# A change to a kernel

A Trainium2 kernel in raw Bass. Each change is traced through the code before it is run; then its result is given, and at the end why.

## The inputs

From the reference program:

~~~python
kernel_name = 'mk_adj_resnorm_d1_adj_r2_d5c88d'
_drawn_inputs = setup_inputs
def setup_inputs(seed: int=0):
    np.random.seed(seed)
    _w = jnp.asarray
    def _rec_inputs():
        import jax
        import jax.numpy as jnp
        _gk = jax.random.key(seed)
        x = -0.0005207 + 1.001 * jax.random.normal(jax.random.fold_in(_gk, 1), (2048, 256), jnp.float32)
        _a = jax.random.bernoulli(jax.random.fold_in(_gk, 2), 0.00390625, (2048, 2048))
        _a = jnp.logical_or(_a, jnp.swapaxes(_a, -1, -2))
        _a = jnp.logical_or(_a, jnp.eye(2048, dtype=bool))
        adj = _a.astype(jnp.int32)
        return (x, adj)
    x, adj = _rec_inputs()
    def _L0_gnn_setup():
        import jax, jax.numpy as jnp
        import numpy as np
        N = 2048
        STATE_DIM = 256
        OUTPUT_DIM = 256
        N_STEPS = 5
        W_STD = 0.02
        def _lin_params(key, out_dim, in_dim):
            W = jax.random.normal(key, (out_dim, in_dim), dtype=jnp.float32) * W_STD
            b = jnp.zeros((out_dim,), dtype=jnp.float32)
            return (W, b)
        key = jax.random.key(seed)
        ks = jax.random.split(key, 10)
        prop_state = jax.random.normal(ks[0], (N, STATE_DIM), dtype=jnp.float32)
        A = jax.random.randint(ks[1], (N, N), 0, 2, dtype=jnp.int64)
        in_W, in_b = _lin_params(ks[2], STATE_DIM, STATE_DIM)
        out_W, out_b = _lin_params(ks[3], STATE_DIM, STATE_DIM)
        r_W, r_b = _lin_params(ks[4], STATE_DIM, 3 * STATE_DIM)
        z_W, z_b = _lin_params(ks[5], STATE_DIM, 3 * STATE_DIM)
        h_W, h_b = _lin_params(ks[6], STATE_DIM, 3 * STATE_DIM)
        o1_W, o1_b = _lin_params(ks[7], STATE_DIM, STATE_DIM)
        o2_W, o2_b = _lin_params(ks[8], OUTPUT_DIM, STATE_DIM)
        return {'prop_state': prop_state, 'A': A, 'in_W': in_W, 'in_b': in_b, 'out_W': out_W, 'out_b': out_b, 'r_W': r_W, 'r_b': r_b, 'z_W': z_W, 'z_b': z_b, 'h_W': h_W, 'h_b': h_b, 'o1_W': o1_W, 'o1_b': o1_b, 'o2_W': o2_W, 'o2_b': o2_b}
    _L0_gnn_all = _L0_gnn_setup()
    _L0_gnn_in = {k: v for k, v in _L0_gnn_all.items() if k in ('in_W', 'in_b', 'out_W', 'out_b', 'r_W', 'r_b', 'z_W', 'z_b', 'h_W', 'h_b', 'o1_W', 'o1_b', 'o2_W', 'o2_b')}
    del _L0_gnn_all
    return {'x': x, 'adj': adj, 'L0_gnn_in_W': _L0_gnn_in['in_W'], 'L0_gnn_in_b': _L0_gnn_in['in_b'], 'L0_gnn_out_W': _L0_gnn_in['out_W'], 'L0_gnn_out_b': _L0_gnn_in['out_b'], 'L0_gnn_r_W': _L0_gnn_in['r_W'], 'L0_gnn_r_b': _L0_gnn_in['r_b'], 'L0_gnn_z_W': _L0_gnn_in['z_W'], 'L0_gnn_z_b': _L0_gnn_in['z_b'], 'L0_gnn_h_W': _L0_gnn_in['h_W'], 'L0_gnn_h_b': _L0_gnn_in['h_b'], 'L0_gnn_o1_W': _L0_gnn_in['o1_W'], 'L0_gnn_o1_b': _L0_gnn_in['o1_b'], 'L0_gnn_o2_W': _L0_gnn_in['o2_W'], 'L0_gnn_o2_b': _L0_gnn_in['o2_b']}
def setup_inputs(seed=0):
    import zlib
    import numpy as np
    out = dict(_drawn_inputs(seed))
    spreads = {'L0_gnn_in_b': (0.0, 0.298),
     'L0_gnn_out_b': (0.0, 0.1),
     'L0_gnn_r_b': (0.0, 2.0),
     'L0_gnn_z_b': (0.0, 2.0),
     'L0_gnn_h_b': (0.0, 0.8),
     'L0_gnn_o1_b': (0.0, 0.1),
     'L0_gnn_o2_b': (0.0, 0.1)}
    factors = {'L0_gnn_r_W': 200.0}
    for name, (base, spread) in spreads.items():
        noise = np.random.default_rng([zlib.crc32(name.encode()), seed]).standard_normal(out[name].shape)
        drawn = base * np.exp(spread * noise) if base else spread * noise
        out[name] = jnp.asarray(drawn.astype(out[name].dtype))
    for name, factor in factors.items():
        out[name] = (out[name] * factor).astype(out[name].dtype)
    return out
~~~

## The kernel

This version passes the check below. Parts that the changes do not touch are left out, as marked.

~~~python
from contextlib import ExitStack
import concourse.bass as bass
from concourse import mybir
F32 = mybir.dt.float32
F32R = mybir.dt.float32r
I32 = mybir.dt.int32
U32 = mybir.dt.uint32
U16 = mybir.dt.uint16
U8 = mybir.dt.uint8
ALU = mybir.AluOpType
ACT = mybir.ActivationFunctionType
P = 128
CW = 512
# ... lines 14 to 16 left out
def wait(eng, sem, value):
    if not isinstance(value, int) or value > 0:
        eng.wait_ge(sem, value)
def fast_path(nc, block, flag, flag_ready, y_stored, x, adj, in_W, in_b, out_W, out_b, r_W, r_b, z_W, z_b, h_W, h_b,
              o1_W, o1_b, o2_W, o2_b, out):
    N, D = x.shape
    NB, NC, DB = N // P, N // CW, D // P
    BC = CW // P
    NG = 3
    R, Z, H = range(NG)
    HI, LO = range(2)
    NP = NB // 2
    RING, STAGES = 4, 3
    LEAD = RING
# ... lines 31 to 35 left out
    S_TWO, TWO = NC * DB, DB
# ... lines 37 to 56 left out
    with ExitStack() as ctx:
        def sb(name, shape, dt=F32):
            return ctx.enter_context(nc.sbuf_tensor(name, shape, dt))
        def sem(name):
            return ctx.enter_context(nc.semaphore(name))
        ident = sb("ident", [P, P])
# ... lines 63 to 66 left out
        stateT = sb("stateT", [P, DB, N])
        fold = sb("fold", [P, 2, DB, NG, D], F32R)
        own = sb("own", [P, 2, DB, NG, D], F32R)
        t_flat = sb("t_flat", [P, 2 * 3 * CW], F32R)
# ... lines 71 to 73 left out
        degree = sb("degree", [P, N], U16)
# ... lines 75 to 80 left out
        x_raw = work[:, :, :].rearrange("p a w -> p (a w)").rearrange("p (b d) -> p b d", d=D)
# ... lines 82 to 94 left out
        above = sb("above", [P, NC * NP])
        differ = sb("differ", [P, 2 * NC])
# ... lines 97 to 110 stand in the diff
        deg_scratch = res.rearrange("p c w -> p (c w)")[:, NR + 2 * D:NR + 4 * D]
        staged = [stage[:, n] for n in range(STAGES)]
        staged.append(a8[:, 0, NB // 2:, :].bitcast(I32).rearrange("p b w -> p (b w)").rearrange("p (j w) -> p j w", j=2))
        for h in range(2):
            staged.append(a8[:, 1, h * NB // 2:(h + 1) * NB // 2, :].bitcast(I32)
# ... lines 116 to 118 left out
        IN_RES = len(staged)
        staged += [res[:, c, :].bitcast(I32).rearrange("p (j w) -> p j w", j=2) for c in range(NC - 1)]
        AGAIN = [*range(STAGES), *range(IN_RES, len(staged))]
        def slot_of(q):
            late_q = q - len(staged)
# ... lines 124 to 129 stand in the diff
        FIRST_CHECK = (LAST - 1) * (NC - 1) * 2 * DB
        flat_stage = stage[:, :, :, :].rearrange("p s a w -> p (s a w)")
# ... lines 132 to 137 left out
        SQ, NQ = 32, P // 32
# ... lines 139 to 146 left out
        bank = [ctx.enter_context(nc.psum_tensor(f"bank{i}", [P, CW], F32)) for i in range(8)]
        SQ, NQ = 32, P // 32
# ... lines 149 to 156 left out
        stage_loaded = [sem(f"f_stage_loaded{i}") for i in range(len(staged))]
        x_loaded = [sem(f"f_x_loaded{c}") for c in range(NC)]
# ... lines 159 to 161 left out
        r_loaded = [sem(f"f_r_loaded{k}") for k in range(NG)]
        w_loaded = [sem(f"f_w_loaded{g}") for g in range(1, NG)]
# ... lines 164 to 169 stand in the diff
        deg_part_ready = sem("f_deg_part_ready")
        degree_done = sem("f_degree_done")
# ... lines 172 to 181 left out
        x_turned = sem("f_x_turned")
        x_read = sem("f_x_read")
        prep_done = sem("f_prep_done")
        prep_hi = sem("f_prep_hi")
        prep_read = sem("f_prep_read")
        pair_stored = sem("f_pair_stored")
        pair_ready = sem("f_pair_ready")
# ... lines 189 to 203 left out
        turned = sem("f_turned")
# ... lines 205 to 207 left out
        o_stored = sem("f_o_stored")
# ... lines 209 to 236 left out
        y_dve = sem("f_y_dve")
# ... lines 238 to 251 stand in the diff
            return bank[(n + 8 - N_PREP % 8) % 8]
        out_v = out.rearrange("(b p) d -> p b d", p=P)
        x_v = x.rearrange("(b p) d -> p b d", p=P)
# ... lines 255 to 261 left out
        def _(sp):
            def turn_store(t, k):
                sp.wait_ge(turned, DB * (t * NC + k + 1))
                wait(sp, rows_loaded[k], 16 * NQ * NQ * t)
                sp.dma_start(turned_dram[k].rearrange("r a c m d -> (r a) (c m d)"),
                             turned_T.rearrange("p c b e d -> p (c b e d)")).then_inc(turn_stored[k], 16)
            def turn_move(t):
                k = NC - 1
                sp.wait_ge(turned, DB * NC * (t + 1))
                for n in range(NQ - 1):
                    for r in range(NQ):
                        sp.dma_start(rows[n * SQ:(n + 1) * SQ, LO, k * BC:(k + 1) * BC, :].bitcast(F32)
                                     .rearrange("a b (e r d) -> a (b e) r d", e=DB, r=NQ)[:, :, r, :],
                                     turned_T[r * SQ:(r + 1) * SQ, n].rearrange("p b e d -> p (b e) d")).then_inc(rows_loaded[k], 16)
            def turn_load(t, k):
                sp.wait_ge(turn_stored[k], 16 * (t + 1))
                if t == 0:
                    sp.wait_ge(pair_used, (NC - 1) * NP + 2 * (k + 1))
# ... lines 280 to 289 left out
            for k in range(2):
                sp.dma_start(gate_raw[R][:, :, k * D:(k + 1) * D], r_v[:, :, k * D:(k + 1) * D]).then_inc(r_loaded[k], 16)
            for n, (w, s) in enumerate(((in_W, in_loaded), (out_W, out_loaded))):
                sp.dma_start(lin_raw[:, n], w.rearrange("(b p) k -> p b k", p=P)).then_inc(s, 16)
# ... lines 294 to 317 stand in the diff
                        sp.wait_ge(x_plus, k + 1)
                        sp.dma_start(x_dram[:, k * BC:(k + 1) * BC, :], x_raw[:, k * BC:(k + 1) * BC, :]).then_inc(x_kept[k], 16)
                    if q == IN_RES - 1:
                        for n, b in ((R, r_b), (Z, z_b), (H, h_b), (NG, o1_b)):
                            sp.dma_start(bias[:, n], b.rearrange("(b p) -> p b", p=P), allow_slow_non_contiguous=True)\
                              .then_inc(b_loaded, 16)
                    if loads > 1:
                        before = slot if loads == 2 else q - len(AGAIN)
# ... lines 326 to 331 stand in the diff
            turn_store(0, 2)
            turn_load(0, 2)
            turn_move(0)
            for t in range(1, LAST):
# ... lines 336 to 339 left out
                if t == LAST - 1:
                    sp.wait_ge(squares_turned, NQ)
# ... lines 342 to 350 left out
            sp.dma_start(t_flat[:, 0:4 * DB * D].bitcast(F32), o_dram).then_inc(o_back, 16)
# ... lines 352 to 355 left out
            for a, b in zip(starts, starts[1:]):
                dve_blocks, pool_blocks = (sum(m < b for m in blocks) for blocks in (BY_DVE, BY_POOL))
                wait(sp, y_dve, dve_blocks)
                wait(sp, y_pool, pool_blocks)
# ... lines 360 to 362 left out
        def _(pool):
            nc.gpsimd.memset(ident[:, :], 0.0).then_inc(zeroed, 1)
# ... lines 365 to 377 left out
            def sum_bytes(c):
                pool.wait_ge(pair_stored, (c + 1) * NP)
                pool.wait_ge(pair_ready, IN_SUMS + 1)
                wait(pool, deg_part_ready, c)
                n = c * (len(TREE) - 1)
                for level, w in enumerate(TREE):
                    src = words[:, c, :] if level == 0 else deg_sum[:, :]
                    wait(pool, byte_sum, n)
                    add(deg_sum[:, 0:w], src[:, 0:w], src[:, w:2 * w], deg_summed if level == len(TREE) - 1 else byte_sum)
                    n += level < len(TREE) - 1
            def sum_blocks(side, some):
# ... lines 389 to 394 left out
                for n in some:
                    out_, u, v, op = steps[n]
                    if n >= 2:
                        pool.wait_ge(summed, 6 * side + n)
# ... lines 399 to 405 stand in the diff
                nc.gpsimd.tensor_tensor(xc, xc, o2_bb[:, :].unsqueeze(1).broadcast_to([P, BC, D]), ALU.add).then_inc(x_plus, 1)
# ... lines 407 to 409 left out
            pool.wait_ge(pair_ready, (NC - 1) * NP + 4)
            pool.wait_ge(pair_stored, (NC - 1) * NP + 4)
            sum_blocks(0, range(2))
            pool.wait_ge(state_new, 2 * TWO)
# ... lines 414 to 420 left out
            nc.gpsimd.tensor_tensor(hid_c[c % 2][LO][:, e, :], stateT[:, e, c * CW:(c + 1) * CW],
                                    hid_c[c % 2][HI][:, e, :].bitcast(F32), ALU.subtract).then_inc(hid_lo_pool, 1)
# ... lines 423 to 427 left out
        def _(pe):
# ... lines 429 to 432 left out
            def degrees(c):
                pe.wait_ge(deg_part_ready, c + 1)
                nc.tensor.matmul(t_bank[:, :], ones_r[:, :], deg_part[:, :], start=True, stop=True).then_inc(degree_done, 1)
            def multiply(c, p, d, tile, first, last, goes_on=False):
                for jj in range(2):
                    j = 2 * p + jj
                    for part in (HI, LO):
                        m = nc.tensor.matmul(u_bank[2 * (c % 2) + d][:, :], rows[:, part, j, d * P:(d + 1) * P], tile[:, jj, :],
                                             start=(first and jj == 0 and part == HI), stop=(last and jj == 1 and part == LO),
                                             skip_group_check=goes_on)
# ... lines 443 to 449 stand in the diff
                        pe.wait_ge(x_split, p // 2 + 1)
                    for d in range(DB):
                        last = multiply(c, p, d, ring[:, p % RING], p == 0, p == NP - 1)
                        if p == NP - 1 and d == 0:
# ... lines 454 to 462 left out
            def aggregate_pair(t, side):
                pe.wait_ge(u_lo, t * S_TWO + side * 2 * TWO)
                for n, (kind, p) in enumerate(ORDER):
                    tile = ring[:, n % RING]
                    if n in BY_ACT:
                        pe.wait_ge(pair_ready, groups(t, side, len(BY_ACT), S_PAIR + BY_ACT.index(n) + 1))
# ... lines 469 to 485 left out
                    else:
                        if side == 0:
                            pe.wait_ge(row_lo, row_count(t, (p // 2, p % 2)))
                        for d in range(DB):
# ... lines 490 to 492 left out
                            last = multiply(kind, p, d, tile, restart, p == NP - 1, kind == 0)
                            if p == NP - 1 and d == 0:
                                last.then_inc(agg_done, 1)
                    last.then_inc(pair_used, 1)
# ... lines 497 to 503 stand in the diff
                for s in range(2 * DB):
                    g, e = s // DB, s % DB
                    wait(pe, gate_read, t * S_GATE + c * GATE + s - 2)
# ... lines 507 to 512 left out
                    if s == 0:
                        pe.wait_ge(u_lo, t * S_TWO + (c + 1) * TWO)
# ... lines 515 to 517 left out
                for e in range(DB):
                    s = 2 * DB + e
                    wait(pe, gate_read, t * S_GATE + c * GATE + s - 2)
# ... lines 521 to 524 left out
                pe.wait_ge(rs_lo, t * S_TWO + (c + 1) * TWO)
                for e in range(DB):
                    own_part(g_bank[(2 * DB + e) % 3], H, e, rs_c, True).then_inc(gate_done, 1)
# ... lines 528 to 537 left out
            def step(t, first=False):
# ... lines 539 to 545 left out
                else:
                    for side in range(2):
                        aggregate_pair(t, side)
# ... lines 549 to 566 stand in the diff
                        def fold_product(k, m, first, last_one):
                            return nc.tensor.matmul(b_[:, k * D:(k + 1) * D], lin_raw[:, m // DB, m % DB, k * P:(k + 1) * P],
                                                    gate_T[g % 2][:, m, :], start=first, stop=last_one)
                        if g == R:
                            for _ in range(KEEP_WARM):
                                nc.tensor.matmul(bank[1][:, 0:P], ident[:, :], ones[:, :], start=True, stop=True)
                            for n_, loaded in enumerate((in_loaded, out_loaded)):
                                pe.wait_ge(prep_read, times_read((n_, g)))
# ... lines 575 to 578 left out
                        else:
                            for n_ in range(2):
                                pe.wait_ge(prep_read, times_read((n_, g)))
                            for k in range(DB):
# ... lines 583 to 593 stand in the diff
                        for k in range(DB):
                            for b in range(DB):
                                kk = first_block + k
                                last = nc.tensor.transpose(b_[:, (k * DB + b) * P:(k * DB + b + 1) * P],
                                                           raw[:, b, kk * P:(kk + 1) * P], ident[:, :])
# ... lines 599 to 603 left out
            def hidden(c):
                v = fin_c[c]
                for k in range(DB):
                    pe.wait_ge(fin_lo, c * DB + k + 1)
                    for e in range(DB):
                        if k == 0:
                            wait(pe, hid_act, (c - 1) * DB + e + 1)
# ... lines 611 to 614 left out
            def output(c):
# ... lines 616 to 623 left out
                for b in range(BC):
                    for k in range(DB):
                        last = three(out_bank[c][b // 2][:, b % 2 * D:(b % 2 + 1) * D],
                                     v[HI][:, k, b * P:(b + 1) * P], v[LO][:, k, b * P:(b + 1) * P],
                                     o_w[:, HI, 1, k, :], o_w[:, LO, 1, k, :], k == 0, k == DB - 1)
                    if b % 2 == 1:
                        last.then_inc(o_done, 1)
            pe.wait_ge(const_ready, 8)
            pe.wait_ge(ones_ready, 1)
# ... lines 633 to 639 stand in the diff
            for side in range(2):
                aggregate_pair(LAST, side)
# ... lines 642 to 652 left out
        def _(act):
            def high(out_, in_, s):
                nc.scalar.activation(out_, in_, ACT.Copy).then_inc(s, 1)
            def expand_staged(c, p):
                q = c * NP + p
                wait(act, pair_used, q + 1 - RING)
# ... lines 659 to 661 left out
            def cast(t, side, k):
# ... lines 663 to 668 left out
                if kind in (P6, P7, P3):
# ... lines 670 to 672 left out
                    nc.scalar.activation(ring[:, n % RING].rearrange("p j w -> p (j w)"), sums[:, 1 - side, m, h * 2 * CW:(h + 1) * 2 * CW],
                                         ACT.Identity, bias=minus[:, m // 2:m // 2 + 1]).then_inc(pair_ready, 1)
# ... lines 675 to 677 left out
            def copy_p1(t, side):
# ... lines 679 to 681 left out
                else:
                    act.wait_ge(u_lo, t * S_TWO + TWO)
                nc.scalar.activation(temp[0], u_bank[0][:, :], ACT.Copy).then_inc(p1_copied, 1)
            def u_source(c, d):
                return (u_bank[0][:, :], temp[0], gates[:, H, 0, :], gates[:, H, 1, :])[2 * (c % 2) + d]
            def split_u(t, c, d, first):
                if first and d == 0 or (c % 2, d) == (0, 0):
                    act.wait_ge(agg_done, t * NC + c + 1)
                elif first:
                    act.wait_ge(pair_used, (c + 1) * NP)
                else:
                    act.wait_ge(mixed, groups(t, c // 2, 6, C12 + 2 * (c % 2) + d - 1))
                wait(act, u_used, t * NC + c)
                high(u_c[:, HI, d, :], u_bank[2 * (c % 2) + d][:, :] if first else u_source(c, d), u_hi)
# ... lines 696 to 701 stand in the diff
                k = NC - 1
                act.wait_ge(turned, DB * NC * (t + 1))
                for n in range(NQ - 1, NQ):
                    for r in some:
                        act.dma_start(rows[n * SQ:(n + 1) * SQ, LO, k * BC:(k + 1) * BC, :].bitcast(F32)
                                      .rearrange("a b (e r d) -> a (b e) r d", e=DB, r=NQ)[:, :, r, :],
                                      turned_T[r * SQ:(r + 1) * SQ, n].rearrange("p b e d -> p (b e) d")).then_inc(rows_loaded[k], 16)
            def row_high(t, k, h):
                if k in ADDED:
                    act.wait_ge(t_raw, (t - 1) * 4 + ADDED.index(k) + 1)
                    if k == T2 and isinstance(t, int) and t == 1:
                        act.wait_ge(o_stored, 16)
# ... lines 714 to 718 left out
                elif k == "b11":
                    act.wait_ge(rows_loaded[0], 16 * NQ * NQ * t)
                    high(rows[:, HI, 0:BC, 0:P], rows[:, LO, 0:BC, 0:P].bitcast(F32), row_hi)
                else:
                    act.wait_ge(rows_loaded[k], 16 * NQ * NQ * t)
# ... lines 724 to 730 left out
            def rs_high(t, c, e):
                wait(act, gate_done, t * S_GATE + c * GATE)
                act.wait_ge(rs_ready, t * S_TWO + c * TWO + e + 1)
                high(rs_c[:, HI, e, :], tmp[:, e, :], rs_hi)
            def gate_chunk(t, c, first, last):
                if first and c < NC - 1:
                    degree_part(c)
                if first and c == 0:
                    act.wait_ge(b_loaded, 16 * (NG + 1))
                if c == NC - 1 or c == 1 and not first:
                    return gate_chunk_two(t, c, first, last)
                for s in range(GATE):
                    if (c, s) == (NC - 2, 2 * DB - 1) and not last:
                        row_high(t + 1, T1, 0)
                        row_high(t + 1, T2, 0)
# ... lines 746 to 751 stand in the diff
                        final_split(FINAL_AT[c, s])
# ... lines 753 to 764 left out
            def gate_chunk_two(t, c, first, last):
# ... lines 766 to 795 left out
                gate(t, c, 3)
# ... lines 797 to 805 stand in the diff
            def final_high(c, e):
                act.wait_ge(state_new, LAST * S_TWO + c * TWO + e + 1)
                high(fin_c[c][HI][:, e, :], stateT[:, e, c * CW:(c + 1) * CW], fin_hi)
# ... lines 809 to 811 left out
            def hidden_tanh(c, e):
                act.wait_ge(hid_done, c * DB + e + 1)
                nc.scalar.activation(stateT[:, e, c * CW:(c + 1) * CW], u_bank[e][:, :], ACT.Tanh,
                                     bias=bias[:, NG, e:e + 1]).then_inc(hid_act, 1)
            def hidden_high(c, e):
                act.wait_ge(hid_act, c * DB + e + 1)
                wait(act, o_done, (c - 1) * (BC // 2))
# ... lines 819 to 848 left out
            def step(t, first=False, last=False):
# ... lines 850 to 859 stand in the diff
                    for c in range(NC):
# ... lines 861 to 863 left out
                else:
                    for side in range(2):
                        aggregate_pair(t, side)
                        for c in range(2 * side, 2 * side + 2):
# ... lines 868 to 875 stand in the diff
                        if what == "x":
                            x_high(m)
                        elif what == "turned":
                            turned_x(m)
                        else:
                            expand_staged(0, m)
            def x_high(m):
                act.wait_ge(x_loaded[m], 16)
                high(rows[:, HI, m * BC:(m + 1) * BC, :], x_raw[:, m * BC:(m + 1) * BC, :], x_hi)
            def turned_x(m):
                act.wait_ge(x_turned, m + 1)
                nc.scalar.activation(stateT[:, m % DB, m // DB * CW:(m // DB + 1) * CW], bank[m][:, :], ACT.Copy)\
                  .then_inc(x_read, 1)
            prepare()
            step(0, first=True)
            with act.Fori(1, LAST) as t:
# ... lines 892 to 920 left out
        def _(dve):
            def low(out_, in_, hi_, s):
                nc.vector.tensor_tensor(out_, in_, hi_.bitcast(F32), ALU.subtract).then_inc(s, 1)
# ... lines 924 to 932 left out
            def mix(t, side, what):
# ... lines 934 to 943 left out
                    dve.wait_ge(p1_copied, groups(t, side, 1, 1))
# ... lines 945 to 950 stand in the diff
                    dve.wait_ge(rows_loaded[0], 16 * NQ * NQ * t)
                    if t == 1:
                        dve.wait_ge(deg_part_ready, NC)
                else:
                    if k == T2:
                        dve.wait_ge(rows_loaded[1], 16 * NQ * NQ * t)
# ... lines 957 to 961 left out
                raw = lambda b, d: rows[:, LO, b:b + BC, d * P:(d + 1) * P].bitcast(F32)
                first_, second = (s.rearrange("p (b d) -> p b d", b=BC) for s in temp)
                out_, a, b = {T1: (first_, raw(0, 1), raw(0, 0)), T2: (second, raw(BC, 1), first_),
                              T4: (first_, raw(BC, 0), second), T3: (second, second, raw(0, 0))}[k]
                nc.vector.tensor_tensor(out_, a, b, ALU.subtract).then_inc(t_raw, 1)
            def store_pair(c, p):
                q = c * NP + p
                slot, loads = slot_of(q)
# ... lines 970 to 975 stand in the diff
                nc.vector.tensor_scalar(a8[:, c, 2 * p:2 * p + 2, :], staged[slot].bitcast(U32), 1.0, 0.0,
                                        ALU.mult, ALU.max, accum_out=above[:, q:q + 1]).then_inc(pair_stored, 1)
            def pack(i):
# ... lines 979 to 987 left out
                wait(dve, packed, i)
# ... lines 989 to 994 left out
            def check(n):
                if n == 0:
                    dve.wait_ge(squares_moved, 16 * NQ * NQ)
                wait(dve, check_read, n)
# ... lines 999 to 1003 left out
            def split_u(t, c, d):
                dve.wait_ge(u_hi, t * S_TWO + c * TWO + d + 1)
                source = u_bank[2 * (c % 2) + d][:, :] if t == 0 or (c % 2, d) == (0, 0) else (temp[0], gates[:, H, 0, :], gates[:, H, 1, :])[2 * (c % 2) + d - 1]
                low(u_c[:, LO, d, :], source, u_c[:, HI, d, :], u_lo)
            def split_state(t, c, e):
                dve.wait_ge(st_hi, t * S_TWO + c * TWO + e + 1)
# ... lines 1010 to 1044 left out
            def rs(t, c, e):
# ... lines 1046 to 1048 left out
                if c == NC - 1 or c == 1 and t > 0:
                    dve.wait_ge(state_new, t * S_TWO + (c - 1) * TWO + e + 1)
                nc.vector.tensor_tensor(tmp[:, e, :], gates[:, R, e, :], stateT[:, e, c * CW:(c + 1) * CW],
                                        ALU.mult).then_inc(rs_ready, 1)
            def rs_low(t, c, e):
                dve.wait_ge(rs_hi, t * S_TWO + c * TWO + e + 1)
                low(rs_c[:, LO, e, :], tmp[:, e, :], rs_c[:, HI, e, :], rs_lo)
            def update(t, c, between=None, first_gate=None):
                old = [stateT[:, e, c * CW:(c + 1) * CW] for e in range(DB)]
                n = 2 * (t * S_TWO + c * TWO)
                for e in range(DB):
                    dve.wait_ge(gate_act, t * S_GATE + c * GATE + H * DB + e + 1)
                    nc.vector.tensor_tensor(tmp[:, e, :], gates[:, H, e, :], old[e], ALU.subtract).then_inc(chain, 1)
                if first_gate:
                    first_gate()
                for e in range(DB):
                    dve.wait_ge(chain, n + e + 1)
                    nc.vector.tensor_tensor(tmp[:, e, :], tmp[:, e, :], gates[:, Z, e, :], ALU.mult).then_inc(chain, 1)
# ... lines 1067 to 1071 left out
            def turn_state(t, k):
                n = 2 * (t * S_TWO + k * TWO)
                for e in range(DB):
                    dve.wait_ge(chain, n + 2 * DB)
                    dve.wait_ge(state_new, t * S_TWO + k * TWO + e + 1)
                    nc.vector.transpose(turned_T[:, :, :, e, :].rearrange("p c b d -> p b c d"),
                                        stateT[:, e, k * CW:(k + 1) * CW].rearrange("p (b c d) -> p b c d", b=BC, c=NQ)).then_inc(turned, 1)
            ROWS_AT = {(2, 2): [("add", T1), ("add", T2)], (2, 3): [("low", ROWS[0]), ("low", ROWS[1]), ("add", T4), ("add", T3)],
                       (3, 3): [("low", op) for op in ROWS[2:7]]}
            def gate_chunk(t, c, first, last):
# ... lines 1082 to 1086 left out
                def final(s):
                    if last and (c, s) == (NC - 1, 2):
                        split_hidden(1)
                    if last and (c, s) in FINAL_AT:
                        final_split(FINAL_AT[c, s])
# ... lines 1092 to 1097 stand in the diff
                        if what == "add":
                            t_add(t + 1, k)
                        else:
                            row_low(t + 1, *k)
                if first:
                    dve.wait_ge(degree_done, c + 1)
                    nc.vector.tensor_copy(degree[:, c * CW:(c + 1) * CW], t_bank[:, :]).then_inc(degree_read, 1)
# ... lines 1105 to 1163 left out
            def test_symmetry(t, n):
                i = (t - 1) * (NC - 1) * 2 * DB + n
# ... lines 1166 to 1171 stand in the diff
                elif 0 <= i - FIRST_CHECK < NPK * NC:
                    check(i - FIRST_CHECK)
# ... lines 1174 to 1215 left out
            def step(t, first=False, last=False):
# ... lines 1217 to 1224 stand in the diff
                    aggregate(t, 1)
# ... lines 1226 to 1229 left out
                else:
                    for side in range(2):
                        aggregate_pair(t, side)
                        for c in range(2 * side, 2 * side + 2):
                            gate_chunk(t, c, first, last)
                            if last and c == NPK - 1:
# ... lines 1236 to 1243 stand in the diff
                        dve.wait_ge(prep_done, n + 1)
                        nc.vector.tensor_copy(gate_T[g % 2][:, kind * DB:(kind + 1) * DB, :].rearrange("p k d -> p (k d)"),
                                              prep_bank(n)[:, :]).then_inc(prep_read, 1)
                    for what, m in DVE_AHEAD.get((kind, g), ()):
# ... lines 1248 to 1251 left out
            def x_low(m):
                dve.wait_ge(x_hi, m + 1)
                low(rows[:, LO, m * BC:(m + 1) * BC, :], x_raw[:, m * BC:(m + 1) * BC, :],
                    rows[:, HI, m * BC:(m + 1) * BC, :], x_split)
            def degree_weight(g):
# ... lines 1257 to 1263 left out
                for e in range(DB):
                    wait(dve, deg_w_ready, g * DB + e)
# ... lines 1266 to 1360 left out
def general_path(nc, block, flag, flag_ready, fast_stored, fast_stores, x, adj, in_W, in_b, out_W, out_b, r_W, r_b, z_W, z_b, h_W, h_b,
                 o1_W, o1_b, o2_W, o2_b, out):
    N, D = x.shape
    NB = N // P
    NC = N // CW
    DB = D // P
    BC = CW // P
    NG = 3
    KB = NG * DB
    R, Z, H = range(NG)
    with ExitStack() as ctx:
        def sb(name, shape, dt=F32):
            return ctx.enter_context(nc.sbuf_tensor("g_" + name, shape, dt))
        def pb(name, shape, dt=F32):
            return ctx.enter_context(nc.psum_tensor("g_" + name, shape, dt))
        def sem(name):
            return ctx.enter_context(nc.semaphore("g_" + name))
        a_dram = nc.dram_tensor("a_dram", [N, N], F32, kind="Internal").ap()
        at_dram = nc.dram_tensor("at_dram", [N, N], F32, kind="Internal").ap()
        ident = sb("ident", [P, P])
        xb = sb("xb", [P, NB, D])
        stateT = sb("stateT", [P, DB, N])
        lin_raw = sb("lin_raw", [P, 4, DB, D])
        lin_T = sb("lin_T", [P, 4, DB, D])
        gate_raw = sb("gate_raw", [P, DB, NG * D])
# ... lines 1386 to 1403 left out
        bank = [pb(f"bank{i}", [P, CW]) for i in range(8)]
# ... lines 1405 to 1438 left out
        x_v = x.rearrange("(b p) d -> p b d", p=P)
# ... lines 1440 to 1715 left out
~~~

## The check

Each version is built for the chip and then run in the instruction-level simulator with its race detector on. The run must end, and the outputs must be finite and agree with the reference within bounds. A version can fail by a data race, a semaphore race, a deadlock, NaN or inf, wrong values, a read of memory that it has not written, or a refusal by the build. The simulator fills memory that was never written with NaN and refuses most reads of bytes that still belong to an earlier tile.

## Change 1, to the kernel above

~~~diff
--- before.py
+++ after.py
@@ -97,14 +97,15 @@
         odd = sb("odd", [P, 3])
         o_w = t_flat[:, 0:4 * DB * D].rearrange("p (a n k d) -> p a n k d", a=2, n=2, k=DB)
         t_rows = t_flat[:, :].rearrange("p (a n w) -> p a n w", a=2, n=3)
-        deg_part = t_flat[:, 0:CW]
+        deg_part = t_flat[:, 4 * DB * D:4 * DB * D + CW]
         res = sums[:, :, :, :].rearrange("p s k w -> p (s k w)").bitcast(F32).rearrange("p (c w) -> p c w", c=NC - 1)
         temp = [deg_sum[:, 0:CW].bitcast(F32), deg_sum[:, CW:2 * CW].bitcast(F32)]
         late = a8[:, 2:4, :, :].rearrange("p c b w -> p (c b w)").bitcast(F32)
         NR = DB * NG * D
         early = stateT[:, :, :].rearrange("p d n -> p (d n)")
         gate_raw = [g.rearrange("p (b k) -> p b k", b=DB) for g in (late[:, 0:NR], late[:, NR:2 * NR], res.rearrange("p c w -> p (c w)")[:, 0:NR])]
-        o_raw = late[:, 2 * NR:2 * NR + 2 * DB * D].rearrange("p (n b k) -> p n b k", n=2, b=DB)
+        o_squares = late[:, 2 * NR:2 * NR + 2 * DB * D].rearrange("p (n w) -> p n w", n=2)
+        o_T = late[:, 2 * NR - 2 * DB * D:2 * NR].rearrange("p (n w) -> p n w", n=2)
         gate_T = [g.rearrange("p (m d) -> p m d", d=D) for g in (early[:, 0:2 * DB * D], degree[:, :].bitcast(F32))]
         lin_raw = early[:, 2 * DB * D:4 * DB * D].rearrange("p (n b k) -> p n b k", n=2, b=DB)
         lin_bb = res.rearrange("p c w -> p (c w)")[:, NR:NR + 2 * D].rearrange("p (n d) -> p n d", n=2)
@@ -124,6 +125,7 @@
             return (q, 1) if late_q < 0 else (AGAIN[late_q % len(AGAIN)], late_q // len(AGAIN) + 2)
         def last_in(slot):
             return max(q for q in range(NC * NP) if slot_of(q)[0] == slot)
+        x_spare = {1: stateT[:, :, 3 * CW:4 * CW], 2: stateT[:, :, 3 * CW:4 * CW], 3: staged[0].bitcast(F32)}
         PACK = 8
         NPK = NB // PACK
         N_PACKS = 2 * NPK * (PACK - 1)
@@ -164,6 +166,11 @@
         in_loaded = sem("f_in_loaded")
         out_loaded = sem("f_out_loaded")
         o_loaded = sem("f_o_loaded")
+        o_turned = sem("f_o_turned")
+        o_hi = sem("f_o_hi")
+        o_split = sem("f_o_split")
+        x_squares = [sem(f"f_x_squares{c}") for c in range(NC)]
+        x_moved = sem("f_x_moved")
         byte_sum = sem("f_byte_sum")
         deg_summed = sem("f_deg_summed")
         deg_w_ready = sem("f_deg_w_ready")
@@ -238,14 +245,13 @@
         y_pool = sem("f_y_pool")
         y_act = sem("f_y_act")
         std_ready = sem("f_std_ready")
-        N_PREP = NG * 4 + 2
+        N_PREP = NG * 4
         PREP = [(0, R), (1, R), ("fold", R), (0, Z), (1, Z), ("own", Z), ("own", R), (0, H), (1, H), ("own", H),
-                ("fold", Z), ("o", 0), ("o", 1), ("fold", H)]
-        SPLIT = [item for item in PREP if item[0] in ("own", "fold", "o")]
-        ACT_AHEAD = {("own", H): [("x", 0)], ("o", 1): [("x", 1), ("x", 2)],
-                     ("fold", H): [("turned", 0), ("pair", 0), ("turned", 1), ("pair", 1)]}
-        DVE_AHEAD = {("own", H): [("degree", R)], ("fold", Z): [("degree", Z)],
-                     ("o", 1): [("x", 0), ("degree", H)], ("fold", H): [("x", 1), ("x", 2)]}
+                ("fold", Z), ("fold", H)]
+        SPLIT = [item for item in PREP if item[0] in ("own", "fold")]
+        ACT_AHEAD = {("own", H): [("x", 0)],
+                     ("fold", Z): [("turned", 0), ("turned", 1), ("x", 1), ("pair", 0), ("pair", 1)]}
+        DVE_AHEAD = {("own", H): [("x", 0), ("degree", R)], ("fold", Z): [("degree", Z), ("x", 1), ("degree", H)]}
         def times_read(item):
             return PREP.index(item) + 1
         def prep_bank(n):
@@ -294,24 +300,43 @@
             sp.dma_start(gate_raw[Z], z_W.rearrange("(b p) k -> p b k", p=P)).then_inc(w_loaded[0], 16)
             sp.dma_start(gate_raw[R][:, :, 2 * D:], r_v[:, :, 2 * D:]).then_inc(r_loaded[2], 16)
             sp.dma_start(gate_raw[H], h_W.rearrange("(b p) k -> p b k", p=P)).then_inc(w_loaded[1], 16)
-            for n, w in enumerate((o1_W, o2_W)):
-                sp.dma_start(o_raw[:, n], w.rearrange("(b p) k -> p b k", p=P)).then_inc(o_loaded, 16)
             for n, b in enumerate((in_b, out_b)):
                 sp.dma_start(lin_bb[:, n], b.partition_broadcast(P)).then_inc(io_b_loaded, 16)
-            for c in range(NC):
-                sp.dma_start(x_raw[:, c * BC:(c + 1) * BC, :], x_v[:, c * BC:(c + 1) * BC, :]).then_inc(x_loaded[c], 16)
+            def o_load():
+                for n, w in enumerate((o1_W, o2_W)):
+                    for q in range(NQ):
+                        for k in range(DB):
+                            sp.dma_start(o_squares[q * SQ:(q + 1) * SQ, n, k * D:(k + 1) * D].rearrange("a (i c) -> a i c", c=SQ),
+                                         w[:, k * P + q * SQ:k * P + (q + 1) * SQ].rearrange("(i a) c -> a i c", a=SQ)).then_inc(o_loaded, 16)
+            def x_load(c, spare):
+                for q in range(NQ):
+                    for e in range(DB):
+                        sp.dma_start(spare[q * SQ:(q + 1) * SQ, e, :].rearrange("a (i c) -> a i c", c=SQ),
+                                     x[c * CW:(c + 1) * CW, e * P + q * SQ:e * P + (q + 1) * SQ].rearrange("(i a) c -> a i c", a=SQ))\
+                          .then_inc(x_squares[c], 16)
             for c in range(NC):
                 for p in range(NP):
                     q = c * NP + p
+                    if q < NP and q % 2 == 0:
+                        k = q // 2
+                        sp.dma_start(x_raw[:, k * BC:(k + 1) * BC, :], x_v[:, k * BC:(k + 1) * BC, :]).then_inc(x_loaded[k], 16)
                     if (c, p) == (NC - 1, NP // 2):
                         turn_store(0, 0)
+                    if (c, p) == (2, 1):
+                        o_load()
+                    if (c, p) == (2, 2):
+                        sp.wait_ge(prep_read, times_read(("fold", H)))
+                        x_load(1, x_spare[1])
+                    if (c, p) == (NC - 1, 2):
+                        sp.wait_ge(x_moved, DB)
+                        x_load(2, x_spare[2])
                     slot, loads = slot_of(q)
                     if q == IN_RES:
                         sp.wait_ge(deg_w_ready, NG * DB)
                         sp.wait_ge(prep_read, times_read(("own", NG - 1)))
                         sp.dma_start(o2_bb, o2_b.partition_broadcast(P)).then_inc(o2_b_loaded, 16)
-                    if q == IN_RES + 2:
-                        sp.wait_ge(prep_read, times_read(("o", 1)))
+                    if (c, p) == (NC - 1, 0):
+                        sp.wait_ge(o_split, 2)
                         sp.dma_start(o_dram, t_flat[:, 0:4 * DB * D].bitcast(F32)).then_inc(o_stored, 16)
                     if 2 * NP <= q < 2 * NP + NC:
                         k = q - 2 * NP
@@ -326,6 +351,9 @@
                         sp.wait_ge(pair_ready, before + 1)
                         sp.wait_ge(pair_stored, before + 1)
                     sp.dma_start(staged[slot], adj_v[:, 2 * p:2 * p + 2, c * CW:(c + 1) * CW]).then_inc(stage_loaded[slot], 16)
+            sp.wait_ge(pair_ready, last_in(0) + 1)
+            sp.wait_ge(pair_stored, last_in(0) + 1)
+            x_load(3, x_spare[3])
             turn_store(0, 1)
             for k in range(2):
                 turn_load(0, k)
@@ -399,7 +427,7 @@
                     nc.gpsimd.tensor_tensor(out_, u, v, op).then_inc(summed, 1)
             pool.wait_ge(o2_b_loaded, 16)
             pool.wait_ge(x_hi, NC)
-            pool.wait_ge(x_read, NC * DB)
+            pool.wait_ge(x_read, DB)
             pool.wait_ge(x_split, NC)
             for c in range(NC):
                 xc = x_raw[:, c * BC:(c + 1) * BC, :]
@@ -443,7 +471,8 @@
                 return m
             def aggregate(t, c):
                 wait(pe, u_lo, (c - 1) * TWO)
-                pe.wait_ge(x_read, min(NC * DB, (c + 1) * TWO))
+                pe.wait_ge(x_read, DB)
+                pe.wait_ge(prep_read, times_read(("own", Z)) if c == 0 else N_PREP)
                 for p in range(NP):
                     pe.wait_ge(pair_ready, c * NP + p + 1)
                     if c == 0:
@@ -497,7 +526,7 @@
             def gate_chunk(t, c, first=False, last_step=False):
                 if first:
                     if c == 0:
-                        pe.wait_ge(x_read, NC * DB)
+                        pe.wait_ge(prep_read, N_PREP)
                     if c < NC - 1:
                         degrees(c)
                 pe.wait_ge(st_lo, t * S_TWO + (c + 1) * TWO)
@@ -549,18 +578,17 @@
                         for c in range(2 * side, 2 * side + 2):
                             gate_chunk(t, c)
             def turn_x():
-                for c in range(NC):
-                    pe.wait_ge(x_loaded[c], 16)
-                    for d in range(DB):
-                        m = c * DB + d
-                        pe.wait_ge(prep_read, times_read(PREP[N_PREP + m - 8]))
-                        for b in range(BC):
-                            last = nc.tensor.transpose(bank[m][:, b * P:(b + 1) * P],
-                                                       x_raw[:, c * BC + b, d * P:(d + 1) * P], ident[:, :])
-                        last.then_inc(x_turned, 1)
+                pe.wait_ge(x_loaded[0], 16)
+                pe.wait_ge(prep_read, times_read(("own", Z)))
+                for d in range(DB):
+                    for b in range(BC):
+                        last = nc.tensor.transpose(bank[d][:, b * P:(b + 1) * P], x_raw[:, b, d * P:(d + 1) * P], ident[:, :])
+                    last.then_inc(x_turned, 1)
             def prepare():
                 for n, (kind, g) in enumerate(PREP):
                     b_ = prep_bank(n)
+                    if (kind, g) == ("fold", H):
+                        turn_x()
                     if n >= 8:
                         pe.wait_ge(prep_read, times_read(PREP[n - 8]))
                     if kind == "fold":
@@ -583,11 +611,9 @@
                                 for m in range(2 * DB):
                                     last = fold_product(k, m, m == 0, m == 2 * DB - 1)
                     else:
-                        raw = o_raw[:, g] if kind == "o" else gate_raw[g]
-                        first_block = {0: 0, 1: DB, "own": 2 * DB, "o": 0}[kind]
-                        if kind == "o":
-                            pe.wait_ge(o_loaded, 32)
-                        elif g == R:
+                        raw = gate_raw[g]
+                        first_block = {0: 0, 1: DB, "own": 2 * DB}[kind]
+                        if g == R:
                             pe.wait_ge(r_loaded[first_block // DB], 16)
                         else:
                             pe.wait_ge(w_loaded[g - 1], 16)
@@ -633,7 +659,6 @@
             for _ in range(WARM_UP):
                 nc.tensor.matmul(bank[1][:, 0:P], ident[:, :], ones[:, :], start=True, stop=True)
             prepare()
-            turn_x()
             step(0, first=True)
             with pe.Fori(1, LAST) as t:
                 step(t)
@@ -696,6 +721,8 @@
             def split_state(t, c, e):
                 if not (isinstance(t, int) and t == 0):
                     act.wait_ge(state_new, (t - 1) * S_TWO + c * TWO + e + 1)
+                elif c > 0:
+                    act.wait_ge(x_moved, (c - 1) * DB + e + 1)
                 wait(act, gate_done, t * S_GATE + (c - 1) * GATE + 2 * DB)
                 high(st_c[:, HI, e, :], stateT[:, e, c * CW:(c + 1) * CW], st_hi)
             def turn_move(t, some):
@@ -746,6 +773,8 @@
                     gate(t, c, s)
                     if first and (c, s) == (NC - 2, 0):
                         degree_part(NC - 1)
+                    if first and c == 0 and s in (2, 3):
+                        o_high(s - 2)
                     if s < DB:
                         rs_high(t, c, s)
                     if last and (c, s) in FINAL_AT:
@@ -797,9 +826,10 @@
                 next_cast()
                 gate(t, c, 4)
                 gate(t, c, 5)
+            def o_high(n):
+                act.wait_ge(o_turned, n + 1)
+                high(o_w[:, HI, n].rearrange("p k d -> p (k d)"), o_T[:, n], o_hi)
             def degree_part(c):
-                if c == 0:
-                    act.wait_ge(o_stored, 16)
                 act.wait_ge(deg_summed, c + 1)
                 wait(act, degree_done, c)
                 high(deg_part[:, :], deg_sum[:, 0:TREE[-1]].bitcast(U8), deg_part_ready)
@@ -850,10 +880,9 @@
                 if first:
                     for p in range(DB, NP):
                         expand_staged(0, p)
-                        turned_x(p)
-                        if p == DB:
-                            x_high(NC - 1)
-                    act.wait_ge(x_read, NC * DB)
+                        if p % 2 == 0 and p < NP - 2:
+                            x_high(p // 2 + 1)
+                    act.wait_ge(x_read, DB)
                     for p in range(LEAD):
                         expand_staged(1, p)
                     aggregate(t, 1)
@@ -868,8 +897,8 @@
                             gate_chunk(t, c, first, last)
             def prepare():
                 for n, (kind, g) in enumerate(PREP):
-                    if kind in ("own", "fold", "o"):
-                        dst = o_w[:, HI, g] if kind == "o" else (own if kind == "own" else fold)[:, HI, :, g, :]
+                    if kind in ("own", "fold"):
+                        dst = (own if kind == "own" else fold)[:, HI, :, g, :]
                         act.wait_ge(prep_done, n + 1)
                         high(dst, prep_bank(n)[:, :].rearrange("p (k d) -> p k d", d=D), prep_hi)
                     for what, m in ACT_AHEAD.get((kind, g), ()):
@@ -945,6 +974,20 @@
                 else:
                     dve.wait_ge(mixed, groups(t, side, 6, what - 1))
                 nc.vector.tensor_tensor(b, u_bank[bank_][:, :], a, ALU.add).then_inc(mixed, 1)
+            def o_turn(n):
+                if n == 0:
+                    dve.wait_ge(o_loaded, 16 * 2 * NQ * DB)
+                nc.vector.transpose(o_T[:, n], o_squares[:, n]).then_inc(o_turned, 1)
+            def o_low(n):
+                dve.wait_ge(o_hi, n + 1)
+                low(o_w[:, LO, n].rearrange("p k d -> p (k d)"), o_T[:, n], o_w[:, HI, n].rearrange("p k d -> p (k d)"), o_split)
+            def x_turn(c):
+                dve.wait_ge(x_squares[c], 16 * NQ * DB)
+                wait(dve, x_moved, (c - 1) * DB)
+                for e in range(DB):
+                    nc.vector.transpose(stateT[:, e, c * CW:(c + 1) * CW], x_spare[c][:, e, :]).then_inc(x_moved, 1)
+            MOVED_AT = {(0, 1): [(o_turn, 0), (o_turn, 1)], (0, 3): [(o_low, 0)], (0, 4): [(o_low, 1)], (0, 5): [(x_turn, 1)],
+                        (1, 5): [(x_turn, 2)], (2, 1): [(x_turn, 3)]}
             def t_add(t, k):
                 if k == T1:
                     dve.wait_ge(u_lo, t * S_TWO - TWO)
@@ -970,6 +1013,8 @@
                 dve.wait_ge(stage_loaded[slot], 16 * loads)
                 if q == 2 * NP:
                     dve.wait_ge(x_plus, NC)
+                if q == 3 * NP:
+                    dve.wait_ge(o_split, 2)
                 if q in (NP // 2, NP):
                     dve.wait_ge(pair_ready, (IN_CHUNK_0 if q < NP else IN_CHUNK_1) + 1)
                     dve.wait_ge(pair_stored, (IN_CHUNK_0 if q < NP else IN_CHUNK_1) + 1)
@@ -1092,6 +1137,8 @@
                     if last and (c, s) == (NC - 1, 0):
                         split_hidden(0)
                 def next_rows(n):
+                    for move, m in MOVED_AT.get((c, n), ()) if first else ():
+                        move(m)
                     if last or (c, n) not in ROWS_AT:
                         return
                     for what, k in ROWS_AT[c, n]:
@@ -1166,6 +1213,7 @@
                 if 0 <= i < N_PACKS:
                     if i == 0:
                         dve.wait_ge(pair_stored, S_PAIR)
+                        dve.wait_ge(x_moved, (NC - 1) * DB)
                     pack(i)
                 elif 0 <= i - N_PACKS < 2 * NQ and (i - N_PACKS) % 2 == 1:
                     turn_squares((i - N_PACKS) // 2)
@@ -1217,8 +1265,8 @@
                 if first:
                     for p in range(NP):
                         store_pair(0, p)
-                        if p == LEAD - 1:
-                            x_low(NC - 1)
+                        if p in (1, 3):
+                            x_low(2 + p // 2)
                     for p in range(LEAD):
                         store_pair(1, p)
                     dve.wait_ge(deg_w_ready, NG * DB)
@@ -1236,8 +1284,8 @@
                                 odd_count()
             def prepare():
                 for n, (kind, g) in enumerate(PREP):
-                    if kind in ("own", "fold", "o"):
-                        dst = o_w[:, :, g] if kind == "o" else (own if kind == "own" else fold)[:, :, :, g, :]
+                    if kind in ("own", "fold"):
+                        dst = (own if kind == "own" else fold)[:, :, :, g, :]
                         dve.wait_ge(prep_hi, SPLIT.index((kind, g)) + 1)
                         low(dst[:, LO], prep_bank(n)[:, :].rearrange("p (k d) -> p k d", d=D), dst[:, HI], prep_read)
                     else:
~~~

### Trace

1. Hunks in the diff's order.
 - `deg_part` moves in `t_flat` from columns 0:512 to 2048:2560. `o_raw` gives way to `o_squares` (late[3072:4096]) and `o_T` (late[2048:3072]).
 - `x_spare` names stateT columns 1536:2048 twice, and `staged[0]` once.
 - New semaphores are `o_turned`, `o_hi`, `o_split`, `x_squares`, `x_moved`.
 - `N_PREP` goes from 14 to 12. PREP, SPLIT, ACT_AHEAD and DVE_AHEAD are rewritten.
 - SP interleaves x loads with pair loads and adds `o_load` and `x_load`.
 - Pool waits for `x_read` DB instead of NC*DB.
 - PE changes its waits in `aggregate` and `gate_chunk`, shrinks `turn_x` to chunk 0, and moves it before ("fold", H).
 - ACT gains an `x_moved` wait and `o_high`, loses the `o_stored` wait, and moves `turned` to ("fold", Z) and the `x_high` calls.
 - DVE gains `o_turn`, `o_low`, `x_turn`, MOVED_AT and three waits, and moves its `x_low` calls.

2. `deg_part` against `o_w`. 4 * DB * D = 2048, and `o_w` is 0:2048. `t_flat` has 3072 columns, so 2048:2560 is inside it and disjoint from `o_w`. Dropping `act.wait_ge(o_stored, 16)` in `degree_part(0)` therefore exposes nothing in these bytes. The later T2 rows keep their own printed `o_stored` wait.

3. Bank rotation with N_PREP = 12. `prep_bank(n)` is bank[(n + 4) % 8]: n = 0 gives bank 4, n = 4 gives bank 0, n = 5 gives bank 1, and n = 11 gives bank 7. The new `turn_x` writes banks 0 and 1. Their last prep users are n = 4, (1, Z), and n = 5, ("own", Z). `pe.wait_ge(prep_read, times_read(("own", Z)))` asks for 6, and DVE makes the prep reads in order, so both banks are free. KEEP_WARM writes bank 1 only at n = 2. That question is closed.

4. Can `turn_x` before ("fold", H) hang? It needs `x_loaded[0]`, which SP issues at q = 0 before any of the pair waits, and `prep_read` 6, which is long past. ACT's `turned_x(0)` needs `x_turned` 1. DVE's `x_low(1)` needs `x_hi` 2, which ACT produces after `turned` 0 and 1. No edge of this set returns to PE's `turn_x`, so there is no cycle.

5. What does `turned_x` overwrite, and who may still read it? For m = 0 it writes `stateT[:, 0, 0:512]`, which is flat columns 0:512. For m = 1 it writes `stateT[:, 1, 0:512]`, flat 2048:2560. `early` is stateT flattened as (d n). `gate_T[0]` is `early[:, 0:2 * DB * D]`, flat 0:1024, holding four blocks m of 256 columns. `gate_T[1]` lies in `degree`. `lin_raw` is flat 1024:2048. So `turned_x(0)` writes exactly blocks 0 and 1 of `gate_T[0]`.

6. Who uses `gate_T[0]` late? The index is `g % 2`, with R = 0, Z = 1, H = 2, so H uses `gate_T[0]` again. DVE fills it at n = 7, (0, H), and n = 8, (1, H), by `tensor_copy(gate_T[g % 2][:, kind * DB:(kind + 1) * DB, :]`. PE reads it at n = 11, ("fold", H), through `fold_product`, whose moving operand is `gate_T[g % 2][:, m, :]` for m = 0 to 3.

7. The order on ACT. The loop in `prepare` makes the high part of ("fold", Z) at n = 10 after `prep_done` 11. It then walks ACT_AHEAD[("fold", Z)], whose first item is ("turned", 0). Only after all five items does it reach n = 11 and `act.wait_ge(prep_done, 12)`. Before the change the turned items stood under ("fold", H), after that wait, so the fold H products were finished before `turned_x(0)` wrote.

8. The order on PE. At n = 11 it runs `turn_x()`: four transposes into bank 0, `x_turned` becomes 1, four into bank 1, `x_turned` becomes 2. It then waits for `prep_read` 4 (from `PREP[n - 8]`, n = 3), then `prep_read` 8 and 9 for (0, H) and (1, H), and starts the fold products. None of these waits is on `x_read`. ACT's `turned_x(0)` waits only for `x_turned` 1, which PE raises before the fold H products are issued.

9. Could another edge order the pair? Such an edge must run from PE's fold H matmuls (`prep_done` 12) to ACT before `turned_x(0)`, or from `x_read` to PE before the products. ACT has passed `prep_done` 11 at most. DVE's earlier waits concern n up to 10, so `prep_read` counts carry nothing of n = 11. Program order within PE puts the reads after the `x_turned` increment. The write and the read are unordered, on the same partitions and the same 2 KiB of SBUF. If ACT is quick, the products multiply x^T in place of two blocks of the transposed H weights, so the H fold would also be wrong.

10. The other half, `turned_x(1)` at flat 2048:2560, touches neither `gate_T[0]` nor `lin_raw`. It is clean.

11. SP's `x_load(1)` writes flat 1536:2048 and 3584:4096. The first range overlaps `lin_raw`. `sp.wait_ge(prep_read, times_read(("fold", H)))` asks for 12, after the last product was read out of its bank, so this overlap is ordered. The same kind of guard is what `turned_x(0)` lacks.

12. `x_load(2)` reuses the spare after `x_moved` DB, when both transposes of chunk 1 have read it. `x_load(3)` uses `staged[0]` after both of its last readers have counted. `x_turn(3)` writes columns 1536:2048 after `x_turn(2)` read them; `wait(dve, x_moved, (c - 1) * DB)` orders this.

13. `o_T` lies in late[2048:3072], which overlaps `gate_raw[Z]`. Its PE readers are the transposes up to n = 5, and DVE writes `o_T` in gate chunk 0, long after prep. Both `o_T` and `o_squares` are in a8 chunk 3, whose first store waits for `o_split` 2. The transpose operands are fp32 in SBUF, and their 32×32 block form matches the square-wise loads: for x, 4 quadrants × 2 DMAs gives 128 = `16 * NQ * DB`.

14. The `x_low` order is 0, 1, then 2 at p = 1 and 3 at p = 3. ACT makes the highs 2 and 3 after pairs 2 and 4, where at most `pair_used` 1 is needed, and PE reaches that with `x_split` 1. It runs without a hang as printed.

15. Weighing. The one firm fault is ACT's write of `stateT[:, 0, 0:512]` against PE's ("fold", H) reads of `gate_T[0]`. It holds on every schedule, because the race detector judges missing order, and it falls in the preparation, ahead of anything else. Wrong values might follow from the same overlap, but the race should be reported first. The forecast is a data race.

Verdict before the run: it fails with a data race (chance of passing: 5 in 100).

### Result

The version failed with a data race.

~~~text
RaceCondition: Single-core race (core 0)
WRITE(stateT) without proper synchronization with prior op READ(stateT) which is PE instruction #70, but this WRITE is only synchronized with PE instructions through #61.
Prior Instruction I-742 :  PE Matmult out=[dt.float32@bank7_set+256:[[512, 128], [1, 256]]] in=[dt.float32@stateT_set:[[4096, 128], [1, 256]], dt.float32@stateT_set+1152:[[4096, 128], [1, 128]]] start_tensor_calc=True stop_tensor_calc=False tile_size=(128, 128) tile_position=(0, 0) 
Current Instruction I-2994 : ACT Activation wait:S[f_x_turned]>=1 out=[dt.float32@stateT_set:[[4096, 128], [1, 512]]] in=[dt.float32@bank0_set:[[512, 128], [1, 512]], 0, 1, 0] func=ActivationFunctionType.Copy  update:S[f_x_read]++1
~~~

## Trying a fix

Steps 5 to 9 found this fault: I-2994 is `turned_x(0)` waiting on `f_x_turned` 1, and I-742 is a ("fold", H) product into `bank7` reading `stateT_set` from column 0. The repair must place both turned copies after ACT's wait for `prep_done` 12, hence under ("fold", H).

~~~diff
--- before.py
+++ after.py
@@ -251,5 +251,6 @@
         SPLIT = [item for item in PREP if item[0] in ("own", "fold")]
         ACT_AHEAD = {("own", H): [("x", 0)],
-                     ("fold", Z): [("turned", 0), ("turned", 1), ("x", 1), ("pair", 0), ("pair", 1)]}
+                     ("fold", Z): [("x", 1), ("pair", 0), ("pair", 1)],
+                     ("fold", H): [("turned", 0), ("turned", 1)]}
         DVE_AHEAD = {("own", H): [("x", 0), ("degree", R)], ("fold", Z): [("degree", Z), ("x", 1), ("degree", H)]}
         def times_read(item):
~~~

ACT now reaches `turned_x(0)` only after `prep_done` 12, which the last fold H product raises, so all reads of `gate_T[0]` precede the write. PE's fold H waits on nothing that the copies supply, so no cycle arises. The pairs and `x_high(1)` keep their place. What remains is a second fault hidden by the first, likely around the moved `o_stored` order or the new x squares, whose aliases rest partly on left-out lines. Chance of passing: 72 in 100.

The patched version passed the check.

The pass confirms that holding the copies behind `prep_done` 12 cures the fault; it was not run on a chip. "The repair must place both turned copies" is too strong: only `turned_x(0)` writes `gate_T[0]`. Moving `turned_x(1)` too adds order that this fault does not need. The second fault that the try named as what remains did not show in the check. A wait for `prep_done` `N_PREP` before `turned_x(0)` would also order the pair. The pass tested no hunk alone.

## Why change 1 failed

The deciding rule is that a write must be ordered after every earlier read of the same bytes, and between engines that order comes from waits, directly or through a chain; the message states it for this pair, and the code shows the missing wait. In the kernel before the change, the turned items stood under ("fold", H), behind ACT's wait for that item's `prep_done`.

A run on a chip could go wrong too: the Trainium skill's overview page says engines run in parallel and unsynchronized access to the same memory is a real hazard. Wrong H fold weights could result (not run).

The trace in hindsight. The forecast was right and the cause is the real one. Steps 5 to 9 decided it: the overlap of columns 0:512 with blocks 0 and 1 of `gate_T[0]`, and ACT's wait stopping at `prep_done` 11.

Step 1 is false in "and three waits": outside the new helpers DVE gains two, `dve.wait_ge(o_split, 2)` and `dve.wait_ge(x_moved, (NC - 1) * DB)`.

The patched version settles for the check that the remaining new moves, `o_turn`, `o_low`, `x_turn` and the spare loads, which it leaves as they were, raise nothing. Step 14 leaned on left-out lines of `expand_staged`.

To carry over. When a per-item work list is re-keyed to an earlier item, look up which wait the old key implied, and check every buffer aliased under the moved write for reads and writes after the new key, up to and including the old key's own item, here `gate_T[0]` inside `stateT`.
